# A change to a kernel

A Trainium2 kernel in raw Bass. Each change is traced through the code before it is run; then its result is given, and at the end why.

## The inputs

From the reference program:

~~~python
kernel_name = 'mk_gps_d2_gnn_r8_1495c2'
~~~

The reference program's inputs, by name, type and shape:

~~~text
x: float32 [6250, 256]
src: int32 [200000]
dst: int32 [200000]
edge_type_8: int32 [200000]
node_type_4: int32 [6250]
L0_gnn_k_linears: float32 [4, 256, 256]
L0_gnn_q_linears: float32 [4, 256, 256]
L0_gnn_v_linears: float32 [4, 256, 256]
L0_gnn_a_linears: float32 [4, 256, 256]
L0_gnn_relation_att: float32 [8, 4, 64, 64]
L0_gnn_relation_msg: float32 [8, 4, 64, 64]
L0_gnn_relation_pri: float32 [8, 4]
L0_gnn_skip: float32 [4]
L0_mix_Wqkv: float32 [1536, 256]
L0_mix_Wout: float32 [256, 512]
L0_mix_bout: float32 [256]
L0_ffn_attention_mask: float32 [8, 1, 1, 512]
L0_ffn_wr: float32 [256, 1]
L0_ffn_br: float32 [1]
L0_ffn_w1: float32 [256, 1024]
L0_ffn_b1: float32 [1024]
L0_ffn_w2: float32 [1024, 256]
L0_ffn_b2: float32 [256]
L1_gnn_W1: float32 [256, 64]
L1_gnn_b1: float32 [64]
L1_gnn_g1: float32 [64]
L1_gnn_be1: float32 [64]
L1_gnn_W2: float32 [64, 2]
L1_gnn_b2: float32 [2]
L1_gnn_g2: float32 [2]
L1_gnn_be2: float32 [2]
L1_gnn_Wd: float32 [2, 256]
L1_gnn_bd: float32 [256]
L1_mix_w_norm1: float32 [256]
L1_mix_w_qkv: float32 [256, 768]
L1_mix_w_out: float32 [256, 256]
L1_mix_b_out: float32 [256]
L1_mix_w_norm2: float32 [256]
L1_ffn_Wr: float32 [256, 8]
L1_ffn_br: float32 [8]
L1_ffn_W1: float32 [8, 256, 256]
L1_ffn_b1: float32 [8, 256]
L1_ffn_g1: float32 [8, 256]
L1_ffn_be1: float32 [8, 256]
L1_ffn_m1: float32 [8, 256]
L1_ffn_v1: float32 [8, 256]
L1_ffn_W2: float32 [8, 256, 256]
L1_ffn_b2: float32 [8, 256]
L1_ffn_g2: float32 [8, 256]
L1_ffn_be2: float32 [8, 256]
L1_ffn_m2: float32 [8, 256]
L1_ffn_v2: float32 [8, 256]
L1_ffn_Wo: float32 [8, 256, 256]
L1_ffn_bo: float32 [8, 256]
~~~

## The kernel

This version passes the check below. Parts that the changes do not touch are left out, as marked.

~~~python
from contextlib import ExitStack
import numpy as np
import concourse.bass as bass
from concourse import mybir
F32 = mybir.dt.float32
I32 = mybir.dt.int32
BF16 = mybir.dt.bfloat16
U32 = mybir.dt.uint32
ALU = mybir.AluOpType
ACT = mybir.ActivationFunctionType
AX = mybir.AxisListType
P = 128
N = 6250
# ... lines 14 to 16 left out
NP = NT * P
NB = 50
BW = 126
RB = 13
T = RB * P
G = 8
GROUPS = 208
FULL = E // P
REST = E - FULL * P
NEG = -1.0e30
R, H, DK = 8, 4, 64
C_CNT, C_LAST, C_M, C_EX, C_V = 0, 1, 2, 6, 10
CW = C_V + D
NS = 52
# ... lines 31 to 35 left out
class Chain:
    def __init__(self, eng, sem):
        self.eng, self.sem, self.n, self.base = eng, sem, 0, 0
    def done(self, ins):
        ins.then_inc(self.sem, 1)
        self.n += 1
        return ins
    def settle(self):
        self.eng.wait_ge(self.sem, self.base + self.n)
    def link(self, ins):
        self.done(ins)
        self.settle()
    def enter(self, i, per):
        self.outer, self.per = self.n, per
        self.base, self.n = i * per + self.outer, 0
    def leave(self, count):
        assert self.n == self.per, (self.n, self.per)
        self.base, self.n = 0, self.outer + count * self.per
def wait_alone(eng, gate):
    eng.sem_inc(gate, 1)
def wait_after(eng, sems, i, s, back=0, per=1, less=0):
# ... lines 57 to 60 left out
def wait_count(eng, sem, count):
    if not (isinstance(count, int) and count <= 0):
        eng.wait_ge(sem, count)
# ... lines 64 to 78 left out
def index_tables(nc, sem, bank, c, dram, src, dst, etype, ntype):
    with ExitStack() as ctx:
        def sbt(name, shape, dt=F32):
            return ctx.enter_context(nc.sbuf_tensor(name, shape, dt))
# ... lines 83 to 91 left out
        later = sbt("tiles_later", [P, NB])
# ... lines 93 to 110 left out
        mask = sbt("mask_s", [P, RB, P + 1])
        key = sbt("key", [P, RB])
        cin = sbt("cin", [P, RB])
        cols = sbt("cols_s", [P, T // G, 3, G], F32)
        ends = sbt("ends_s", [P, T // G, 2, G], F32)
# ... lines 116 to 118 left out
        of_type, tri = sbt("of_type", [P, 4]), sbt("earlier", [P, P])
        tiles_i, tiles, first_tile = sbt("tiles_i", [P, 4], I32), sbt("tiles", [P, 4]), sbt("first_tile", [P, 4])
        base, fifty = sbt("base", [P, 4]), sbt("fifty", [P, 1])
        node, at = sbt("node_no", [P, NT]), sbt("at", [P, NT])
        at_i, at_of = sbt("at_i", [P, 3, NT], I32), sbt("at_of", [P, 2, NT])
        kind_f, kind_i = sbt("kind_f", [1, NS]), sbt("kind_i", [1, NS], I32)
        valid, order_f, order_i = sbt("valid", [P, NS]), sbt("order_f", [P, 2, NS]), sbt("order_i", [P, 2, NS], I32)
        place_hot = st[:].rearrange("p b c j -> p (b c j)")[:, 0:NT * P].rearrange("p (t n) -> p t n", n=P)
        tile_hot = cols[:].rearrange("p k c g -> p (k c g)")[:, 0:NT * NS].rearrange("p (t n) -> p t n", n=NS)
        types_cleared, types_in, tri_made, types_counted, types_spread, placed, sorted_, order_ready = (
            sem(x) for x in ("types_cleared", "types_in", "tri_made", "types_counted", "types_spread", "nodes_placed",
# ... lines 130 to 132 left out
        ready, gathered, turned, copied, stored = (sem(x) for x in (
            "step_tiles_ready", "step_rows_gathered", "columns_turned", "columns_copied", "tables_stored"))
        written, low_ready = sem("tile_rows_ready"), sem("low_ready")
        inblock = sem("block_columns_ready")
        block = ctx.enter_context(nc.Block())
        @block.sync
        def _(sp):
# ... lines 140 to 142 left out
            for n, (a, off) in enumerate(((dst, 0), (dst, 1), (src, 0), (etype, 0))):
                sp.dma_start(raw[:, n, 0:12, :], a[off:off + 12 * P * P].rearrange("(b p j) -> p b j", p=P, j=P)).then_inc(loaded, 16)
                rows = FULL - 12 * P
                sp.dma_start(raw[0:rows, n, 12, :],
                             a[off + 12 * P * P:off + FULL * P].rearrange("(p j) -> p j", j=P)).then_inc(loaded, 16)
                sp.dma_start(raw[rows:rows + 1, n, 12, 0:REST - off],
                             a[FULL * P + off:E].rearrange("(a j) -> a j", a=1)).then_inc(loaded, 16)
            last = dst[0:FULL * P].rearrange("(t j) -> t j", j=P)[:, P - 1:P]
            sp.dma_start(prev_i[1:P, 0:1], last[0:P - 1, :], allow_slow_non_contiguous=True).then_inc(loaded, 16)
            for b in range(1, RB):
                rows = min(P, FULL - (b * P - 1))
                sp.dma_start(prev_i[0:rows, b:b + 1], last[b * P - 1:b * P - 1 + rows, :],
                             allow_slow_non_contiguous=True).then_inc(loaded, 16)
# ... lines 156 to 159 left out
            sp.dma_start(dram["order"].rearrange("p a n -> p (a n)"), order_i[:].rearrange("p a n -> p (a n)")).then_inc(stored, 16)
            sp.dma_start(dram["valid"], valid[:]).then_inc(stored, 16)
            sp.dma_start(dram["kinds"].unsqueeze(0), kind_i[:]).then_inc(stored, 16)
            sp.wait_ge(inblock, 1)
            sp.dma_start(dram["rel_rows"].rearrange("(b p) j -> p b j", p=P), rel[:]).then_inc(stored, 16)
# ... lines 165 to 171 stand in the diff
                         cols[:].rearrange("p k c g -> p (k c g)")).then_inc(stored, 16)
            sp.dma_start(dram["ends"].rearrange("p k c g -> p (k c g)"),
# ... lines 174 to 180 stand in the diff
            v.memset(types_i[:], 9).then_inc(types_cleared, 1)
            v.memset(raw[:, 0:2, :, :], N).then_inc(filled, 1)
            v.memset(raw[:, 2:4, :, :], 0).then_inc(filled, 1)
            v.memset(prev_i[:], -1).then_inc(filled, 1)
            v.wait_ge(types_in, 16)
            v.wait_ge(c["ready"], c["n"])
            ch.done(v.tensor_scalar(fifty[:], c["pcol"][:], float(NT), 1.0, ALU.mult, ALU.add))
            ch.link(v.tensor_copy(types[:], types_i[:]))
            ch.done(v.tensor_scalar(node[:], c["iota"][:, 0:NT], fifty[:], None, ALU.add))
            for n in range(4):
                ch.done(v.tensor_scalar(is_type[:, n, :], types[:], float(n), None, ALU.is_equal))
            ch.settle()
            ch.done(v.scalar_tensor_tensor(node[:], types[:], 4.0, node[:], ALU.is_lt, ALU.mult))
            for n in range(4):
                ch.done(v.tensor_tensor_scan(rank[:, n, :], is_type[:, n, :], c["zero"][:, 0:NT], 0.0, ALU.add, ALU.add))
            ch.settle()
            v.tensor_copy(of_type[:], rank[:, :, NT - 1]).then_inc(types_counted, 1)
            v.wait_ge(types_spread, 1)
            ch.link(v.tensor_scalar(tiles_i[:], bank[4][:, 4:8], float(P - 1), None, ALU.add))
            ch.link(v.tensor_scalar(tiles_i[:], tiles_i[:], 7, None, ALU.logical_shift_right))
            ch.link(v.tensor_copy(tiles[:], tiles_i[:]))
            ch.link(v.tensor_tensor_scan(first_tile[:], tiles[:], c["zero"][:, 0:4], 0.0, ALU.add, ALU.add))
# ... lines 203 to 221 left out
            v.tensor_tensor(tile_hot, tile_hot, node[:].unsqueeze(2).broadcast_to([P, NT, NS]), ALU.mult).then_inc(placed, 1)
# ... lines 223 to 243 left out
            v.tensor_reduce(later[:, 0:NB - 1], cmp[:].rearrange("p r b -> p b r"), AX.X, ALU.add).then_inc(counted, 1)
# ... lines 245 to 252 left out
            ch.link(v.tensor_tensor_scan(first[:], wide[:], c["zero"][:, 0:NB], 0.0, ALU.add, ALU.add))
# ... lines 254 to 277 left out
            ch.done(v.tensor_copy(slot_i[:], c["pcol"][:]))
# ... lines 279 to 319 left out
        def _(g):
            g.wait_ge(c["ready"], c["n"])
            g.affine_select(out=tri[:], in_=c["ones"][:], compare_op=ALU.is_gt, fill=0.0, base=0, pattern=[[1, P]],
                            channel_multiplier=-1).then_inc(tri_made, 1)
# ... lines 324 to 326 left out
            for b in range(RB):
                g.indirect_dma_start(out=st[:, b, :, :].rearrange("p c j -> p (c j)"), out_offset=None,
                                     in_=dram["tile_rows"],
                                     in_offset=bass.IndirectOffsetOnAxis(ap=tile_i[:, b:b + 1].bitcast(U32), axis=0)
# ... lines 331 to 353 left out
    ident = sb("ident", [P, P])
# ... lines 355 to 357 left out
    pcol = sb("pcol", [P, 1])
# ... lines 359 to 361 left out
    zero = sb("zero", [P, 512])
# ... lines 363 to 365 left out
        def _(g):
            g.memset(ident[:], 0.0).then_inc(made, 1)
            g.iota(iota_i[:], pattern=[[1, P]], base=0, channel_multiplier=0).then_inc(made, 1)
            g.iota(pcol_i[:], pattern=[[0, 1]], base=0, channel_multiplier=1).then_inc(made, 1)
            g.iota(tile_no_i[:], pattern=[[P, RB]], base=0, channel_multiplier=1).then_inc(made, 1)
            g.wait_ge(made, 4)
            g.affine_select(out=ident[:], in_=ident[:], compare_op=ALU.not_equal, fill=1.0, base=0,
                            pattern=[[-1, P]], channel_multiplier=1).then_inc(ready, 1)
        @block.vector
        def _(v):
            v.wait_ge(made, 4)
            v.tensor_copy(iota[:], iota_i[:]).then_inc(ready, 1)
            v.tensor_copy(pcol[:], pcol_i[:]).then_inc(ready, 1)
            v.tensor_copy(tile_no[:], tile_no_i[:]).then_inc(ready, 1)
            v.memset(ones[:], 1.0).then_inc(ready, 1)
            v.memset(zero[:], 0.0).then_inc(ready, 1)
    return dict(ident=ident, iota=iota, pcol=pcol, tile_no=tile_no, ones=ones, zero=zero, ready=ready, n=6)
LT = 5
def layernorm_turned(nc, sem, name, bank, c, x_dram, xt, xn_dram=None):
    with ExitStack() as ctx:
        def sbt(nm, shape, dt=F32):
            return ctx.enter_context(nc.sbuf_tensor(f"{name}_{nm}", shape, dt))
# ... lines 388 to 397 left out
        x_in, stats_made, var_ready, sd_ready, rs_ready, xn_ready, turned, taken, stored = (
            pair(n) for n in ("x_in", "stats", "var", "sd", "rs", "xn", "turned", "taken", "stored"))
        eps_ready = sem(f"{name}_eps")
        gate = sem(f"{name}_gate")
        block = ctx.enter_context(nc.Block())
        rows = x_dram.rearrange("(g t p) d -> g p t d", p=P, t=LT)
        @block.sync
        def _(sp):
            with sp.Fori(0, groups // 2) as i:
                for s in range(2):
                    sp.wait_ge(xn_ready[s], i * LT)
                    sp.dma_start(x[:, s], rows[bass.ds(i * 2 + s, 1)].rearrange("g p t d -> (g p) t d")
                                 ).then_inc(x_in[s], 16)
        @block.gpsimd
        def _(g):
            if xn_dram is not None:
                out = xn_dram.rearrange("(g t p) d -> g p t d", p=P, t=LT)
                with g.Fori(0, groups // 2) as i:
                    for s in range(2):
                        g.wait_ge(xn_ready[s], i * LT + LT)
                        g.dma_start(out[bass.ds(i * 2 + s, 1)].rearrange("g p t d -> (g p) t d"), xn[:, s]
                                    ).then_inc(stored[s], 16)
                for s in range(2):
                    g.wait_ge(stored[s], groups // 2 * 16)
# ... lines 422 to 454 left out
        def _(a):
            a.wait_ge(eps_ready, 1)
            with a.Fori(0, groups // 2) as i:
                for s in range(2):
                    a.wait_ge(var_ready[s], i * LT + LT)
                    a.wait_ge(rs_ready[s], i)
                    a.activation(sd[:, s, :], mv[:, s, :, 1], ACT.Sqrt, bias=eps[:]).then_inc(sd_ready[s], 1)
        @block.tensor
        def _(t):
            with t.Fori(0, groups // 2) as i:
                for s in range(2):
                    t.wait_ge(taken[s], i * 6)
                    for n in range(LT):
                        t.wait_ge(xn_ready[s], i * LT + n + 1)
                        for cc in range(2):
                            ins = t.transpose(bank[3 * s + n // 2][:, (n % 2) * D + cc * P:(n % 2) * D + (cc + 1) * P],
                                              xn[:, s, n, cc * P:(cc + 1) * P], c["ident"][:])
                    ins.then_inc(turned[s], 1)
# ... lines 473 to 477 left out
        def sbt(nm, shape, dt=F32):
            return ctx.enter_context(nc.sbuf_tensor(f"nt_{nm}", shape, dt))
        def sems(*names):
            return (sem(f"nt_{n}") for n in names)
        order, kinds, valid = sbt("order", [P, 2, NS], I32), sbt("kinds", [1, NS], I32), sbt("valid", [P, NS])
# ... lines 483 to 506 left out
        order_in, w_in, wm_in, zeroed, w_turned, w_made, wm_turned, wo_turned, wm_ready = sems(
            "order_in", "w_in", "wm_in", "zeroed", "w_turned", "w_made", "wm_turned", "wo_turned", "wm_ready")
# ... lines 509 to 519 left out
        q_stored, stored = ([sem(f"nt_{n}{s}") for s in range(2)] for n in ("q_stored", "stored"))
        LOADS = 6 + 1 + 8
        block = ctx.enter_context(nc.Block())
# ... lines 523 to 846 left out
def attention_edges(nc, sem, psum, bank, c, dram):
    CHUNK = 16
    with ExitStack() as ctx:
        def sbt(nm, shape, dt=F32):
            return ctx.enter_context(nc.sbuf_tensor(f"ae_{nm}", shape, dt))
# ... lines 852 to 863 left out
        fwd = sbt("fwd", [G * H, P])
        mx = sbt("max", [G * H, P])
        diff = sbt("diff", [G * H, P])
        step_sums = sbt("step_sums", [P, PACK, CW])
        blocks = step_sums[0:1].rearrange("p m n -> p (m n)")[:, 0:T // 2].bitcast(I32)
# ... lines 869 to 873 left out
        rows_in, loaded, gathered, node_hot, expanded, scored, turned = (
            slots(n) for n in ("rows_in", "loaded", "gathered", "node_hot", "expanded", "scored", "turned"))
        maxed, back, exps, weighted, edge_hot, marked = (
            slots(n) for n in ("maxed", "back", "exps", "weighted", "edge_hot", "marked"))
        multiplied, swept, edge_far = slots("multiplied"), slots("swept"), slots("edge_far")
        factors = slots("factors")
        sum_made, sum_added, sum_copied = (sem(f"ae_{n}") for n in ("sum_made", "sum_added", "sum_copied"))
        carry_stored, acc_stored, gate = sem("ae_carry_stored"), sem("ae_acc_stored"), sem("ae_gate")
        t_gate = sem("ae_tensor_gate")
        chunk_in, index_ready, col_ready = (sem(f"ae_{n}") for n in ("chunk_in", "index_ready", "col_ready"))
        block = ctx.enter_context(nc.Block())
# ... lines 885 to 995 left out
            v.tensor_scalar(less_p[:], c["pcol"][:], -1.0, None, ALU.mult).then_inc(place_ready, 1)
# ... lines 997 to 1010 left out
        def _(a):
# ... lines 1012 to 1029 left out
            def mark(i, s):
                wait_after(a, scored, i, s)
                a.wait_ge(col_ready, i * SLOTS + s + 1)
                a.activation(kv[:, s, :, KC + C_LAST], col[:, s, 1, :], ACT.Copy).then_inc(marked[s], 1)
                a.activation(kv[:, s, :, KC + C_CNT], c["ones"][:, 0:G], ACT.Copy).then_inc(marked[s], 1)
# ... lines 1035 to 1052 left out
            def columns(i, s):
# ... lines 1054 to 1057 left out
                a.activation(col[:, s], in_chunk(k, slice(1, 3)), ACT.Copy).then_inc(col_ready, 1)
            def nodes(i, s):
                wait_after(a, rows_in, i, s, per=16)
# ... lines 1061 to 1068 left out
        def _(t):
# ... lines 1070 to 1079 left out
            def turn(i, s):
# ... lines 1081 to 1083 left out
                t.transpose(bank[6][0:G * H, 0:P], sc[:, s, :], c["ident"][:]).then_inc(turned[s], 1)
            def turn_back(i, s):
# ... lines 1086 to 1090 left out
                t.transpose(bank[6][:, P:P + G * H], mx[:], c["ident"][0:G * H, 0:G * H]).then_inc(back[s], 1)
            def total(i, s):
# ... lines 1093 to 1097 left out
                for n in range(G):
# ... lines 1099 to 1101 left out
                    ins = t.matmul(bank[4 + m % 2][:, 0:CW], ohs[:, n, :], kv[:, s, n, KC:2 * D],
# ... lines 1103 to 1106 left out
            t.wait_ge(packed_ready, 1)
            in_turns(t, GROUPS, SLOTS, ((2, look_up), (0, turn), (-1, total), (0, turn_back), (2, expand)))
BIG = float(1 << 24)
TOP = NB * BW - 1
def merge_carried(nc, sem, psum, bank, c, dram):
# ... lines 1112 to 1239 stand in the diff
            return ctx.enter_context(nc.sbuf_tensor(f"aa_{nm}", shape, dt))
        def sems(*names):
            return (sem(f"aa_{n}") for n in names)
        S = 8
        order, kinds = sbt("order", [P, 2, NS], I32), sbt("kinds", [1, NS], I32)
# ... lines 1245 to 1248 left out
        rows = sbt("rows", [P, S, CW])
# ... lines 1250 to 1256 left out
        order_in, w_in, sg_ready, wa_ready, agg_ready, turned, aggt_ready, made, out_ready, zeroed = sems(
            "order_in", "w_in", "sg_ready", "wa_ready", "agg_ready", "turned", "aggt_ready", "made", "out_ready", "zeroed")
        bounded, inverted, biased, cnt_in, sd_ready, dinv_ready = sems(
            "bounded", "inverted", "biased", "cnt_in", "sd_ready", "dinv_ready")
        rows_in, xr_in, xs_in, stored = ([sem(f"aa_{n}{s}") for s in range(S)] for n in ("rows_in", "xr_in", "xs_in", "stored"))
        block = ctx.enter_context(nc.Block())
        @block.sync
        def _(sp):
# ... lines 1265 to 1270 left out
            for j in range(NS):
# ... lines 1272 to 1275 left out
                if j == S - 1:
                    sp.dma_start(cnt[:], dram["sums"].rearrange("(t p) n -> p t n", p=P)[:, :, C_CNT],
                                 allow_slow_non_contiguous=True).then_inc(cnt_in, 16)
                    sp.dma_start(x_out[N:N + P, :], c["zero"][:, 0:D]).then_inc(zeroed, 16)
                    sp.dma_start(x_out[N + P:NP, :], c["zero"][0:NP - N - P, 0:D]).then_inc(zeroed, 16)
            sp.wait_ge(zeroed, 32)
        @block.gpsimd
        def _(g):
            def gather(j):
                wait_count(g, agg_ready, j - S + 1)
                g.indirect_dma_start(out=rows[:, j % S, :], out_offset=None, in_=dram["sums"],
                                     in_offset=bass.IndirectOffsetOnAxis(ap=order[:, 0, j:j + 1].bitcast(U32), axis=0)
                                     ).then_inc(rows_in[j % S], 16)
            def store(j):
                g.wait_ge(out_ready, j + 1)
                g.indirect_dma_start(out=x_out, in_=y[:, j % S, :], in_offset=None,
                                     out_offset=bass.IndirectOffsetOnAxis(ap=order[:, 1, j:j + 1].bitcast(U32), axis=0),
                                     bounds_check=N - 1, oob_is_err=False).then_inc(stored[j % S], 16)
# ... lines 1294 to 1302 left out
        def _(a):
            a.wait_ge(w_in, 64)
            a.activation(sg[:], skip[:], ACT.Sigmoid).then_inc(sg_ready, 1)
            for j in range(NS):
                a.wait_ge(turned, j + 1)
                wait_count(a, made, j - S + 1)
                a.activation(aggt[:, j % S].rearrange("p c n -> p (c n)"), bank[j % 4][:, 0:D], ACT.Copy).then_inc(aggt_ready, 1)
            a.wait_ge(cnt_in, 16)
            a.activation(dinv[:], cnt[:], ACT.Sqrt, bias=c["ones"][:, 0:1]).then_inc(sd_ready, 1)
# ... lines 1312 to 1379 left out
def routed_ffn(nc, sem, psum, bank, c, xt, w, dram, x_in, xn_in, x_out):
# ... lines 1381 to 1383 left out
    with ExitStack() as ctx:
        def sbt(nm, shape, dt=F32):
            return ctx.enter_context(nc.sbuf_tensor(f"rf_{nm}", shape, dt))
        def sems(*names):
            return (sem(f"rf_{n}") for n in names)
# ... lines 1389 to 1391 left out
        wcol, node = sbt("wcol", [P, NT]), sbt("node", [P, NT])
# ... lines 1393 to 1396 left out
        keys = sbt("keys", [P, 2, NT])
# ... lines 1398 to 1400 left out
        tri = sbt("tri", [P, P])
        before, tot, coef, more = sbt("before", [P, NT]), sbt("tot", [P, NT]), sbt("coef", [P, NT]), sbt("more", [P, 1])
# ... lines 1403 to 1406 left out
        router_in, w1_in, w2_in, scored, dve, iota_made, tri_made = sems(
            "router_in", "w1_in", "w2_in", "scored", "dve", "iota_made", "tri_made")
# ... lines 1409 to 1413 left out
        block = ctx.enter_context(nc.Block())
# ... lines 1415 to 1430 left out
        def _(g):
            g.iota(tile_i[:], pattern=[[P, NT]], base=0, channel_multiplier=1).then_inc(iota_made, 1)
            g.affine_select(out=tri[:], in_=c["ones"][:], compare_op=ALU.is_gt, fill=0.0, base=0, pattern=[[1, P]],
                            channel_multiplier=-1).then_inc(tri_made, 1)
            for k in range(NT):
                s = k % S
                g.wait_ge(out_ready, k + 1)
                g.dma_start(x_out[k * P:(k + 1) * P, :], o[:, s, :]).then_inc(slot_out[s], 16)
            for s in range(S):
                g.wait_ge(slot_out[s], NT // S * 16)
# ... lines 1441 to 1551 left out
                ch.link(v.tensor_tensor_scan(coef[:], tot[:], c["zero"][:, 0:NT], 0.0, ALU.add, ALU.add))
# ... lines 1553 to 1603 left out
        def sbt(nm, shape, dt=F32):
            return ctx.enter_context(nc.sbuf_tensor(f"lp_{nm}", shape, dt))
# ... lines 1606 to 1619 left out
        x_in, stats_made, var_ready, sd_ready, rs_ready, xn_ready, turned, taken, stored = (
            pair(n) for n in ("x_in", "stats", "var", "sd", "rs", "xn", "turned", "taken", "stored"))
        squared, y_made, y_ready, y_stored = (pair(n) for n in ("squared", "y_made", "y_ready", "y_stored"))
        eps_ready, w_in, rms_ready, rms_done = (sem(f"lp_{n}") for n in ("eps", "w_in", "rms_ready", "rms_done"))
        gate = sem("lp_gate")
        block = ctx.enter_context(nc.Block())
        rows = x_dram.rearrange("(g t p) d -> g p t d", p=P, t=LT)
        @block.sync
        def _(sp):
            sp.dma_start(wf[:], w1.rearrange("(c p) n -> p c n", p=P)).then_inc(w_in, 16)
            def load(i, s):
                wait_after(sp, xn_ready, i, s, 2, per=LT)
                sp.dma_start(x[:, s], rows[i * 2 + s]).then_inc(x_in[s], 16)
            spelled_out(groups, 2, ((0, load),))
# ... lines 1634 to 1736 left out
        def sbt(nm, shape, dt=F32):
            return ctx.enter_context(nc.sbuf_tensor(f"g1_{nm}", shape, dt))
        def sems(*names):
            return (sem(f"g1_{n}") for n in names)
# ... lines 1741 to 1745 left out
        row = sbt("row", [P, S, G, W])
        ends = sbt("ends", [P, GROUPS, 2, G])
# ... lines 1748 to 1751 left out
        blocks = sbt("blocks", [1, T // 2], I32)
        packed_f, packed = sbt("packed_f", [1, T // G]), sbt("packed", [1, T // G], I32)
        zrow = sbt("zrow", [NP - NB * BW, W])
# ... lines 1755 to 1759 left out
        node, valid = sbt("node_i", [P, NT], I32), sbt("valid", [P, NT])
# ... lines 1761 to 1770 left out
        blocks_in, cleared, added, stored, gate = sems("blocks_in", "cleared", "added", "stored", "gate")
# ... lines 1772 to 1774 left out
        w_ready, xs_ready, projected, z_ready, v_ready, exped, pos, both, k_ready, summed = sems(
            "w_ready", "xs_ready", "projected", "z_ready", "v_ready", "exped", "pos", "both", "k_ready", "summed")
        kvd_ready, joined, kvm_ready = sems("kvd_ready", "joined", "kvm_ready")
        dens, q_ready, q_turned, qt_ready, mixed, h_ready, ss_ready, sd_ready, roots, biased, partial, scaled, o_ready = sems(
            "dens", "q_ready", "q_turned", "qt_ready", "mixed", "h_ready", "ss_ready", "sd_ready", "roots", "biased",
            "partial", "scaled", "o_ready")
        x_loaded, xn_loaded, o_stored = pair("x_loaded"), pair("xn_loaded"), pair("o_stored")
        block = ctx.enter_context(nc.Block())
# ... lines 1783 to 2042 left out
        def sbt(nm, shape, dt=F32):
            return ctx.enter_context(nc.sbuf_tensor(f"{name}_{nm}", shape, dt))
        def sems(*names):
            return (sem(f"{name}_{n}") for n in names)
# ... lines 2047 to 2049 left out
        node, valid = sbt("node_i", [P, NT], I32), sbt("valid", [P, NT])
        part, mu, sd, eps = sbt("part", [P, W]), sbt("mu", [P, W]), sbt("sd", [P, W]), sbt("eps", [P, 1])
        w_in, dve, iota_made, part_ready, mean_made, var_ready, sd_ready, out_ready, stored = sems(
            "w_in", "dve", "iota_made", "part_ready", "mean_made", "var_ready", "sd_ready", "out_ready", "stored")
        on_chip = w_next is None
        loads = 5 - 2 * on_chip + (w_next is not None)
        block = ctx.enter_context(nc.Block())
        @block.sync
        def _(sp):
            if not on_chip:
                sp.dma_start(h[:], sums_in.rearrange("(t p) n -> p t n", p=P)).then_inc(w_in, 16)
                sp.dma_start(o[:], own.rearrange("(t p) n -> p t n", p=P)).then_inc(w_in, 16)
            for n, x in enumerate(w):
                sp.dma_start(vec[:, n, :], x.unsqueeze(0).broadcast_to([P, W])).then_inc(w_in, 16)
            if w_next is not None:
                sp.dma_start(wnx[:].rearrange("p a b -> p (a b)"),
                             w_next.rearrange("a b -> (a b)").unsqueeze(0).broadcast_to([P, W * 2])).then_inc(w_in, 16)
        @block.gpsimd
        def _(g):
            g.iota(node[:], pattern=[[P, NT]], base=0, channel_multiplier=1).then_inc(iota_made, 1)
        @block.tensor
        def _(t):
            for n in range(2):
                t.wait_ge(part_ready, n + 1)
                t.matmul(bank[0][:, 0:W], c["ones"][:], part[:], start=True, stop=True).then_inc(mean_made, 1)
        @block.scalar
        def _(a):
            a.wait_ge(var_ready, 1)
            a.activation(sd[:], part[:], ACT.Sqrt, bias=eps[:]).then_inc(sd_ready, 1)
# ... lines 2079 to 2119 left out
        def sbt(nm, shape, dt=F32):
            return ctx.enter_context(nc.sbuf_tensor(f"{name}_{nm}", shape, dt))
# ... lines 2122 to 2134 left out
        x_in, added, stored = ([sem(f"{name}_{n}{s}") for s in range(3)] for n in ("x_in", "added", "stored"))
        eps_ready, w_in, gate = (sem(f"{name}_{n}") for n in ("eps", "w_in", "gate"))
        block = ctx.enter_context(nc.Block())
        rows = r_dram.rearrange("(g t p) d -> g p t d", p=P, t=LT)
        out = x_out.rearrange("(g t p) d -> g p t d", p=P, t=LT)
        @block.sync
        def _(sp):
            for n in range(2):
                sp.dma_start(vec[:, n, :], w_graph[n].unsqueeze(0).broadcast_to([P, D])).then_inc(w_in, 16)
            def load(i, s):
                k = i * 2 + s
                wait_after(sp, xn_ready, i, s, 3, per=LT)
                wait_count(sp, stored[k % 3], k // 3 * 16)
                sp.dma_start(x[:, k % 3], rows[k]).then_inc(x_in[k % 3], 16)
            spelled_out(groups, 2, ((0, load),))
        @block.gpsimd
        def _(g):
            def store(i, s):
                k = i * 2 + s
                g.wait_ge(added[k % 3], (k // 3 + 1) * 2 * LT)
                g.dma_start(out[k], x[:, k % 3]).then_inc(stored[k % 3], 16)
            spelled_out(groups, 2, ((0, store),))
            for s in range(3):
                g.wait_ge(stored[s], (groups - s + 2) // 3 * 16)
# ... lines 2159 to 2228 left out
        def sbt(nm, shape, dt=F32):
            return ctx.enter_context(nc.sbuf_tensor(f"gn_{nm}", shape, dt))
        def sems(*names):
            return (sem(f"gn_{n}") for n in names)
        ends = sbt("ends", [P, GROUPS, 2, G])
# ... lines 2234 to 2414 left out
NE = 8
EPS_EXP = 1e-3
def expert_mixture(nc, sem, psum, bank, c, xt, w, x_in, out):
    with ExitStack() as ctx:
        def sbt(nm, shape, dt=F32):
            return ctx.enter_context(nc.sbuf_tensor(f"em_{nm}", shape, dt))
        def sems(*names):
            return (sem(f"em_{n}") for n in names)
# ... lines 2423 to 2459 left out
        def _(g):
            with g.Fori(0, NI - 1) as i:
                g.wait_ge(y_added, i * 2 * NE + 2 * NE)
                g.dma_start(out[bass.ds(i * 2 * P, 2 * P), :].rearrange("(t p) d -> p t d", p=P), o[:]).then_inc(stored, 16)
            g.wait_ge(y_added, NI * 2 * NE)
            g.dma_start(out[(NT - 2) * P:N, :], o[0:ROW_LAST, 0, :]).then_inc(stored, 16)
            g.wait_ge(stored, 16 * NI)
# ... lines 2467 to 2542 left out
        def _(v):
# ... lines 2544 to 2559 left out
            v.tensor_tensor(we[:], we[:], top[:].unsqueeze(2).broadcast_to([P, NT, NE]), ALU.subtract).then_inc(centred, 1)
# ... lines 2561 to 2565 left out
            with v.Fori(0, NI) as i:
# ... lines 2567 to 2589 left out
                ch.leave(NI)
def stage(build, nc, *args):
    taken = []
    def sem(name):
        taken.append(nc.alloc_semaphore(name=name))
        return taken[-1]
# ... lines 2596 to 2599 left out
def graph_network(nc, args, out):
    def scratch(name, shape, dt=F32):
        return nc.dram_tensor(name, shape, dt).ap()
    L0 = {k[3:]: v for k, v in args.items() if k.startswith("L0_")}
    L1 = {k[3:]: v for k, v in args.items() if k.startswith("L1_")}
    gnn0, mix0, ffn0 = ({k[4:]: v for k, v in L0.items() if k.startswith(g)} for g in ("gnn_", "mix_", "ffn_"))
# ... lines 2606 to 2612 stand in the diff
        kinds=scratch("tile_types", (NS,), I32), x_sorted=scratch("x_sorted", (NS * P, D)),
        xt_kept=scratch("xt_kept", (P, 2, NS * P)), low=scratch("source_places", (T, P), BF16), pair_sums=scratch("pair_sums", (T, P)),
        narrow=scratch("narrow_sums", (2, NP)))
    x1, x2, x3 = (scratch(f"x{n + 1}", (NP, D)) for n in range(3))
    xn1, xn2 = scratch("xn1", (NP, D)), scratch("xn2", (NP, D))
    r3, y1, s1 = scratch("r3", (NP, D)), scratch("y1", (NP, HID)), scratch("s1", (NP, HID))
    with ExitStack() as ctx:
        def sb(name, shape, dt=F32):
            return ctx.enter_context(nc.sbuf_tensor(name, shape, dt))
        psum = ctx.enter_context(nc.psum_tensor("psum", [P, 8, 512], F32))
        bank = [psum[:, b, :] for b in range(8)]
# ... lines 2624 to 2628 left out
        stage(node_tables, nc, psum, bank, c, dram, args["x"], dict(
# ... lines 2630 to 2664 left out
~~~

## The check

Each version is built for the chip and then run in the instruction-level simulator with its race detector on. The run must end, and the outputs must be finite and agree with the reference within bounds. A version can fail by a data race, a semaphore race, a deadlock, NaN or inf, wrong values, a read of memory that it has not written, or a refusal by the build. The simulator fills memory that was never written with NaN and refuses most reads of bytes that still belong to an earlier tile.

## Change 1, to the kernel above

~~~diff
--- before.py
+++ after.py
@@ -165,7 +165,8 @@
             for b in range(RB):
                 sp.dma_start(dram["mask"][b * P:(b + 1) * P, :, :],
                              mask[:, b, :].unsqueeze(1).broadcast_to([P, H, P + 1])).then_inc(stored, 16)
-            sp.dma_start(dram["keys"].rearrange("(b p) -> p b", p=P), key[:], allow_slow_non_contiguous=True).then_inc(stored, 16)
+            sp.dma_start(dram["keys"][0:T].rearrange("(b p) -> p b", p=P), key[:], allow_slow_non_contiguous=True).then_inc(stored, 16)
+            sp.dma_start(dram["keys"][T:T + P].unsqueeze(0), c["zero"][0:1, 0:P]).then_inc(stored, 16)
             sp.dma_start(dram["blocks"].rearrange("(b p) -> p b", p=P), blk_i[:], allow_slow_non_contiguous=True).then_inc(stored, 16)
             sp.wait_ge(copied, RB)
             sp.dma_start(dram["cols"].rearrange("p k c g -> p (k c g)"),
@@ -174,7 +175,7 @@
                          ends[:].rearrange("p k c g -> p (k c g)")).then_inc(stored, 16)
             sp.wait_ge(low_ready, 1)
             sp.dma_start(dram["low"].rearrange("(b p) j -> p b j", p=P), low[:]).then_inc(stored, 16)
-            sp.wait_ge(stored, 16 * (9 + RB))
+            sp.wait_ge(stored, 16 * (10 + RB))
         @block.vector
         def _(v):
             ch = Chain(v, dve)
@@ -1112,128 +1113,155 @@
     with ExitStack() as ctx:
         def sbt(nm, shape, dt=F32):
             return ctx.enter_context(nc.sbuf_tensor(f"mc_{nm}", shape, dt))
-        row = sbt("row", [P, CW])
-        keyc, keyr = sbt("keyc", [P, 1]), sbt("keyr", [P, P])
-        eq, pen, tri, up = sbt("eq", [P, P]), sbt("pen", [P, P]), sbt("tri", [P, P]), sbt("up", [P, P])
-        later, valid, gi_f, si_f = sbt("later", [P, 1]), sbt("valid", [P, 1]), sbt("gi_f", [P, 1]), sbt("si_f", [P, 1])
-        gi, si = sbt("gi", [P, 1], I32), sbt("si", [P, 1], I32)
-        off, meff, mt, x4 = sbt("off", [P, 1]), sbt("meff", [P, H]), sbt("mt", [H, P]), sbt("x4", [P, H, P])
-        ms, dw, w = sbt("ms", [P, H]), sbt("dw", [P, H]), sbt("w", [P, H])
-        node, mm, mn = sbt("node", [P, CW]), sbt("mm", [P, H]), sbt("mn", [P, H])
-        dab, ab, add = sbt("dab", [P, 2, H]), sbt("ab", [P, 2, H]), sbt("add", [P, CW])
+        def sems(*names):
+            return (sem(f"mc_{n}") for n in names)
+        rows, node, tot = sbt("rows", [P, RB, CW]), sbt("node", [P, RB, CW]), sbt("tot", [P, RB, CW])
+        keyc, keyn, keyr = sbt("keyc", [P, RB]), sbt("keyn", [P, RB]), sbt("keyr", [P, T])
+        key4, ends = sbt("key4", [H, T]), sbt("ends", [H, T + 1])
+        fwd, mx = sbt("fwd", [H, T]), sbt("max", [H, T])
+        eq, chain_hot = sbt("eq", [P, RB, P]), sbt("chain_hot", [P, RB, P])
+        valid, more, gi_f, si_f = (sbt(n, [P, RB]) for n in ("valid", "more", "gi_f", "si_f"))
+        gi, si = sbt("gi", [P, RB], I32), sbt("si", [P, RB], I32)
+        final_p, before = sbt("final_p", [P, 1]), sbt("before", [P, RB])
+        off, off_n = sbt("off", [P, RB]), sbt("off_n", [P, RB])
+        meff, ms, dw, w = (sbt(n, [P, RB, H]) for n in ("meff", "ms", "dw", "w"))
+        mm, mn = sbt("mm", [P, RB, H]), sbt("mn", [P, RB, H])
+        dab, ab = sbt("dab", [P, 2, RB, H]), sbt("ab", [P, 2, RB, H])
         zrow = sbt("zrow", [NP - NB * BW, CW])
-        (rows_in, keys_in, zeroed, zstored, dve, indexed, node_in, merged, scattered, tri_made) = (
-            sem(f"mc_{n}") for n in ("rows_in", "keys_in", "zeroed", "zstored", "dve", "indexed", "node_in", "merged",
-                                     "scattered", "tri_made"))
-        m_ready, m_turned, mt_ready, m_spread, dw_ready, w_ready, scaled, added, dab_ready, ab_ready = (
-            sem(f"mc_{n}") for n in ("m_ready", "m_turned", "mt_ready", "m_spread", "dw_ready", "w_ready", "scaled",
-                                     "added", "dab_ready", "ab_ready"))
-        gate = sem("mc_gate")
+        keys_in, next_in, spread_in, four_in, zeroed, zstored, dve, indexed, node_in = sems(
+            "keys_in", "next_in", "spread_in", "four_in", "zeroed", "zstored", "dve", "indexed", "node_in")
+        m_ready, m_turned, swept, m_back, dw_ready, w_ready, scaled, hots_ready = sems(
+            "m_ready", "m_turned", "swept", "m_back", "dw_ready", "w_ready", "scaled", "hots_ready")
+        dab_ready, ab_ready, added, kept, merged, scattered = sems(
+            "dab_ready", "ab_ready", "added", "kept", "merged", "scattered")
+        CUTS = (0, 4, 8, RB)
+        rows_in = [sem(f"mc_rows_in{n}") for n in range(3)]
         block = ctx.enter_context(nc.Block())
         assert T == GROUPS * G
+        def heads(x, a, b):
+            return x[:, a:b, C_V:CW].rearrange("p b (h d) -> p b h d", h=H)
+        def over_heads(x, a, b):
+            return x[:, a:b].unsqueeze(3).broadcast_to([P, b - a, H, DK])
         @block.sync
         def _(sp):
+            sp.dma_start(keyc[:], dram["keys"][0:T].rearrange("(b p) -> p b", p=P), allow_slow_non_contiguous=True).then_inc(keys_in, 16)
+            sp.dma_start(key4[:], dram["keys"][0:T].unsqueeze(0).broadcast_to([H, T])).then_inc(four_in, 16)
+            for n in range(3):
+                a, b = CUTS[n], CUTS[n + 1]
+                sp.dma_start(rows[:, a:b], dram["carry"][a * P:b * P, :].rearrange("(b p) n -> p b n", p=P)).then_inc(rows_in[n], 16)
+            sp.dma_start(keyn[:], dram["keys"][1:T + 1].rearrange("(b p) -> p b", p=P), allow_slow_non_contiguous=True).then_inc(next_in, 16)
+            sp.dma_start(keyr[:], dram["keys"][0:T].unsqueeze(0).broadcast_to([P, T])).then_inc(spread_in, 16)
             sp.wait_ge(zeroed, 1)
             sp.dma_start(dram["sums"][NB * BW:NP, :], zrow[:]).then_inc(zstored, 16)
             sp.wait_ge(zstored, 16)
-            with sp.Fori(0, RB) as b:
-                sp.wait_ge(merged, b)
-                sp.dma_start(row[:], dram["carry"][bass.ds(b * P, P), :]).then_inc(rows_in, 16)
-                sp.dma_start(keyc[:], dram["keys"][bass.ds(b * P, P)].unsqueeze(1), allow_slow_non_contiguous=True
-                             ).then_inc(keys_in, 16)
-                sp.dma_start(keyr[:], dram["keys"][bass.ds(b * P, P)].unsqueeze(0).broadcast_to([P, P])
-                             ).then_inc(keys_in, 16)
         @block.gpsimd
         def _(g):
-            g.memset(pen[:], 1.0).then_inc(tri_made, 1)
-            g.wait_ge(tri_made, 1)
-            g.affine_select(out=tri[:], in_=pen[:], compare_op=ALU.is_gt, fill=0.0, base=0, pattern=[[1, P]],
-                            channel_multiplier=-1).then_inc(tri_made, 1)
             g.memset(zrow[:], 0.0).then_inc(zeroed, 1)
-            with g.Fori(0, RB) as b:
-                g.wait_ge(indexed, b + 1)
-                g.wait_ge(scattered, b * 16)
-                wait_alone(g, gate)
-                g.indirect_dma_start(out=node[:], out_offset=None, in_=dram["sums"],
-                                     in_offset=bass.IndirectOffsetOnAxis(ap=gi[:].bitcast(U32), axis=0)).then_inc(node_in, 16)
-                g.wait_ge(merged, b + 1)
-                wait_alone(g, gate)
-                g.indirect_dma_start(out=dram["sums"], in_=add[:], in_offset=None,
-                                     out_offset=bass.IndirectOffsetOnAxis(ap=si[:].bitcast(U32), axis=0),
-                                     bounds_check=TOP, oob_is_err=False).then_inc(scattered, 16)
+            g.wait_ge(indexed, 1)
+            for b in range(RB):
+                g.indirect_dma_start(out=node[:, b, :], out_offset=None, in_=dram["sums"],
+                                     in_offset=bass.IndirectOffsetOnAxis(ap=gi[:, b:b + 1].bitcast(U32), axis=0)).then_inc(node_in, 16)
+            for n in range(3):
+                g.wait_ge(merged, n + 1)
+                for b in range(CUTS[n], CUTS[n + 1]):
+                    g.indirect_dma_start(out=dram["sums"], in_=node[:, b, :], in_offset=None,
+                                         out_offset=bass.IndirectOffsetOnAxis(ap=si[:, b:b + 1].bitcast(U32), axis=0),
+                                         bounds_check=TOP, oob_is_err=False).then_inc(scattered, 16)
             g.wait_ge(scattered, RB * 16)
+        @block.scalar
+        def _(a):
+            a.wait_ge(dw_ready, 1)
+            a.activation(w[:], dw[:], ACT.Exp).then_inc(w_ready, 1)
+            a.wait_ge(dab_ready, 2)
+            a.activation(ab[:], dab[:], ACT.Exp).then_inc(ab_ready, 1)
+            for b in range(RB):
+                a.wait_ge(added, b + 1)
+                a.activation(tot[:, b, :], bank[5 + b % 2][:, 0:CW], ACT.Copy).then_inc(kept, 1)
         @block.vector
         def _(v):
             ch = Chain(v, dve)
-            v.wait_ge(tri_made, 2)
-            with v.Fori(0, RB) as b:
-                ch.enter(b, 23)
-                v.wait_ge(keys_in, b * 32 + 32)
-                v.wait_ge(scattered, b * 16)
-                ch.done(v.tensor_scalar(eq[:], keyr[:], keyc[:], None, ALU.is_equal))
-                ch.link(v.tensor_scalar(valid[:], keyc[:], 0.0, None, ALU.is_ge))
-                ch.done(v.tensor_scalar(pen[:], eq[:], -1.0, -NEG, ALU.add, ALU.mult))
-                ch.done(v.tensor_tensor(up[:], eq[:], tri[:], ALU.mult))
-                ch.done(v.scalar_tensor_tensor(gi_f[:], keyc[:], float(-TOP), valid[:], ALU.add, ALU.mult))
-                ch.link(v.tensor_scalar(si_f[:], valid[:], -BIG, BIG, ALU.mult, ALU.add))
-                ch.done(v.tensor_scalar(gi[:], gi_f[:], float(TOP), None, ALU.add))
-                ch.link(v.tensor_reduce(later[:], up[:], AX.X, ALU.max))
-                ch.link(v.scalar_tensor_tensor(si_f[:], later[:], BIG, si_f[:], ALU.mult, ALU.max))
-                v.tensor_scalar(si[:], si_f[:], keyc[:], 0.0, ALU.add, ALU.max).then_inc(indexed, 1)
-                v.wait_ge(rows_in, b * 16 + 16)
-                ch.link(v.tensor_scalar(off[:], row[:, C_LAST:C_LAST + 1], -1.0, -NEG, ALU.add, ALU.mult))
-                v.tensor_scalar(meff[:], row[:, C_M:C_EX], off[:], None, ALU.add).then_inc(m_ready, 1)
-                v.wait_ge(m_turned, b + 1)
-                v.tensor_copy(mt[:], bank[0][0:H, 0:P]).then_inc(mt_ready, 1)
-                v.wait_ge(m_spread, b + 1)
-                ch.link(v.tensor_tensor(x4[:], bank[1].rearrange("p (h n) -> p h n", h=H),
-                                        pen[:].unsqueeze(1).broadcast_to([P, H, P]), ALU.add))
-                ch.link(v.tensor_reduce(ms[:], x4[:], AX.X, ALU.max))
-                v.wait_ge(m_ready, b + 1)
-                v.tensor_tensor(dw[:], meff[:], ms[:], ALU.subtract).then_inc(dw_ready, 1)
-                v.wait_ge(w_ready, b + 1)
-                v.tensor_tensor(row[:, C_EX:C_V], row[:, C_EX:C_V], w[:], ALU.mult).then_inc(scaled, 1)
-                rv = row[:, C_V:CW].rearrange("p (h d) -> p h d", h=H)
-                v.tensor_tensor(rv, rv, w[:].unsqueeze(2).broadcast_to([P, H, DK]), ALU.mult).then_inc(scaled, 1)
-                v.wait_ge(node_in, b * 16 + 16)
-                ch.link(v.tensor_scalar(off[:], node[:, C_LAST:C_LAST + 1], -1.0, -NEG, ALU.add, ALU.mult))
-                ch.link(v.tensor_scalar(mm[:], node[:, C_M:C_EX], off[:], None, ALU.add))
-                ch.link(v.tensor_tensor(mn[:], mm[:], ms[:], ALU.max))
-                ch.done(v.tensor_copy(node[:, C_M:C_EX], mn[:]))
-                v.tensor_tensor(dab[:, 0, :], mm[:], mn[:], ALU.subtract).then_inc(dab_ready, 1)
-                v.tensor_tensor(dab[:, 1, :], ms[:], mn[:], ALU.subtract).then_inc(dab_ready, 1)
-                v.wait_ge(ab_ready, b + 1)
-                v.wait_ge(added, b + 1)
-                nv, av = (x[:, C_V:CW].rearrange("p (h d) -> p h d", h=H) for x in (node, add))
-                sv = bank[2][:, C_V:CW].rearrange("p (h d) -> p h d", h=H)
-                ch.done(v.tensor_tensor(node[:, C_EX:C_V], node[:, C_EX:C_V], ab[:, 0, :], ALU.mult))
-                ch.done(v.tensor_tensor(nv, nv, ab[:, 0, :].unsqueeze(2).broadcast_to([P, H, DK]), ALU.mult))
-                ch.done(v.tensor_tensor(add[:, C_EX:C_V], bank[2][:, C_EX:C_V], ab[:, 1, :], ALU.mult))
-                ch.done(v.tensor_tensor(av, sv, ab[:, 1, :].unsqueeze(2).broadcast_to([P, H, DK]), ALU.mult))
-                ch.done(v.tensor_copy(add[:, C_CNT:C_CNT + 1], bank[2][:, C_CNT:C_CNT + 1]))
-                ch.link(v.memset(add[:, C_LAST:C_EX], 0.0))
-                ch.link(v.tensor_tensor(add[:], add[:], node[:], ALU.add))
-                v.tensor_scalar(add[:, C_LAST:C_LAST + 1], add[:, C_LAST:C_LAST + 1], 1.0, None, ALU.min).then_inc(merged, 1)
-                ch.leave(RB)
-        @block.scalar
-        def _(a):
-            with a.Fori(0, RB) as b:
-                a.wait_ge(dw_ready, b + 1)
-                a.activation(w[:], dw[:], ACT.Exp).then_inc(w_ready, 1)
-                a.wait_ge(dab_ready, b * 2 + 2)
-                a.activation(ab[:], dab[:], ACT.Exp).then_inc(ab_ready, 1)
+            v.wait_ge(keys_in, 16)
+            ch.done(v.tensor_scalar(final_p[:], c["pcol"][:], float(P - 1), None, ALU.is_equal))
+            ch.link(v.tensor_scalar(valid[:], keyc[:], 0.0, None, ALU.is_ge))
+            ch.link(v.scalar_tensor_tensor(gi_f[:], keyc[:], float(-TOP), valid[:], ALU.add, ALU.mult))
+            v.tensor_scalar(gi[:], gi_f[:], float(TOP), None, ALU.add).then_inc(indexed, 1)
+            v.wait_ge(four_in, 16)
+            ch.done(v.memset(ends[:, 0:1], NEG))
+            ch.done(v.memset(ends[:, T:T + 1], NEG))
+            ch.link(v.tensor_tensor(ends[:, 1:T], key4[:, 1:T], key4[:, 0:T - 1], ALU.not_equal))
+            ch.done(v.tensor_scalar(ends[:, 1:T], ends[:, 1:T], NEG, None, ALU.mult))
+            for n in range(3):
+                a, b = CUTS[n], CUTS[n + 1]
+                v.wait_ge(rows_in[n], 16)
+                ch.link(v.tensor_scalar(off[:, a:b], rows[:, a:b, C_LAST], -1.0, -NEG, ALU.add, ALU.mult))
+                v.tensor_tensor(meff[:, a:b], rows[:, a:b, C_M:C_EX], off[:, a:b].unsqueeze(2).broadcast_to([P, b - a, H]), ALU.add
+                                ).then_inc(m_ready, 1)
+            v.wait_ge(next_in, 16)
+            ch.done(v.tensor_scalar(si_f[:], valid[:], -BIG, BIG, ALU.mult, ALU.add))
+            ch.link(v.tensor_tensor(more[:], keyc[:], keyn[:], ALU.is_equal))
+            ch.link(v.scalar_tensor_tensor(si_f[:], more[:], BIG, si_f[:], ALU.mult, ALU.max))
+            ch.link(v.tensor_tensor(si_f[:], si_f[:], keyc[:], ALU.add))
+            ch.done(v.tensor_scalar(si[:], si_f[:], 0.0, None, ALU.max))
+            ch.done(v.tensor_scalar(before[:], keyc[:], 7.0, final_p[:], ALU.add, ALU.mult))
+            ch.settle()
+            ch.link(v.tensor_scalar(before[:], before[:], -7.0, None, ALU.add))
+            v.wait_ge(m_turned, RB)
+            all4 = psum[0:H].rearrange("p b n -> p (b n)")[:, 0:T]
+            ch.link(v.tensor_tensor_scan(fwd[:], ends[:, 0:T], all4, NEG, ALU.add, ALU.max))
+            v.tensor_tensor_scan(mx[:, ::-1], ends[:, 1:T + 1][:, ::-1], fwd[:, ::-1], NEG, ALU.add, ALU.max).then_inc(swept, 1)
+            v.wait_ge(spread_in, 16)
+            for b in range(RB):
+                r = keyr[:, b * P:(b + 1) * P]
+                ins = v.tensor_scalar(eq[:, b, :], r, keyc[:, b:b + 1], None, ALU.is_equal)
+                if b:
+                    ch.done(ins)
+                    ins = v.tensor_scalar(chain_hot[:, b, :], r, before[:, b - 1:b], None, ALU.is_equal)
+                ins.then_inc(hots_ready, 1)
+            v.wait_ge(m_back, 1)
+            ch.link(v.tensor_copy(ms[:].rearrange("p b h -> p (b h)"), bank[4][:, 0:RB * H]))
+            v.tensor_tensor(dw[:], meff[:], ms[:], ALU.subtract).then_inc(dw_ready, 1)
+            v.wait_ge(w_ready, 1)
+            for n in range(3):
+                a, b = CUTS[n], CUTS[n + 1]
+                ch.link(v.tensor_tensor(rows[:, a:b, C_EX:C_V], rows[:, a:b, C_EX:C_V], w[:, a:b], ALU.mult))
+                v.tensor_tensor(heads(rows, a, b), heads(rows, a, b), over_heads(w, a, b), ALU.mult).then_inc(scaled, 1)
+            v.wait_ge(node_in, RB * 16)
+            ch.link(v.tensor_scalar(off_n[:], node[:, :, C_LAST], -1.0, -NEG, ALU.add, ALU.mult))
+            ch.link(v.tensor_tensor(mm[:], node[:, :, C_M:C_EX], off_n[:].unsqueeze(2).broadcast_to([P, RB, H]), ALU.add))
+            ch.link(v.tensor_tensor(mn[:], mm[:], ms[:], ALU.max))
+            v.tensor_tensor(dab[:, 0], mm[:], mn[:], ALU.subtract).then_inc(dab_ready, 1)
+            v.tensor_tensor(dab[:, 1], ms[:], mn[:], ALU.subtract).then_inc(dab_ready, 1)
+            v.wait_ge(ab_ready, 1)
+            for n in range(3):
+                a, b = CUTS[n], CUTS[n + 1]
+                ch.done(v.tensor_tensor(heads(node, a, b), heads(node, a, b), over_heads(ab[:, 0], a, b), ALU.mult))
+                ch.done(v.tensor_tensor(node[:, a:b, C_EX:C_V], node[:, a:b, C_EX:C_V], ab[:, 0, a:b], ALU.mult))
+                v.wait_ge(kept, b)
+                ch.done(v.tensor_tensor(heads(rows, a, b), heads(tot, a, b), over_heads(ab[:, 1], a, b), ALU.mult))
+                ch.done(v.tensor_tensor(rows[:, a:b, C_EX:C_V], tot[:, a:b, C_EX:C_V], ab[:, 1, a:b], ALU.mult))
+                ch.done(v.tensor_tensor(node[:, a:b, C_CNT], node[:, a:b, C_CNT], tot[:, a:b, C_CNT], ALU.add))
+                ch.settle()
+                v.tensor_tensor(node[:, a:b, C_EX:CW], node[:, a:b, C_EX:CW], rows[:, a:b, C_EX:CW], ALU.add).then_inc(merged, 1)
         @block.tensor
         def _(t):
-            with t.Fori(0, RB) as b:
-                t.wait_ge(m_ready, b + 1)
-                t.transpose(bank[0][0:H, 0:P], meff[:], c["ident"][:]).then_inc(m_turned, 1)
-                t.wait_ge(mt_ready, b + 1)
-                for h in range(H):
-                    ins = t.matmul(bank[1][:, h * P:(h + 1) * P], c["ident"][0:H, h:h + 1].broadcast_to([H, P]), mt[:],
-                                   start=True, stop=True)
-                ins.then_inc(m_spread, 1)
-                t.wait_ge(scaled, b * 2 + 2)
-                t.matmul(bank[2][:, 0:CW], eq[:], row[:], start=True, stop=True).then_inc(added, 1)
+            for b in range(RB):
+                n = sum(b >= x for x in CUTS[1:3])
+                t.wait_ge(m_ready, n + 1)
+                t.transpose(bank[b // 4][0:H, b % 4 * P:(b % 4 + 1) * P], meff[:, b, :], c["ident"][:]).then_inc(m_turned, 1)
+            t.wait_ge(swept, 1)
+            for b in range(RB):
+                ins = t.transpose(bank[4][:, b * H:(b + 1) * H], mx[:, b * P:(b + 1) * P], c["ident"][0:H, 0:H])
+            ins.then_inc(m_back, 1)
+            for b in range(RB):
+                n = sum(b >= x for x in CUTS[1:3])
+                t.wait_ge(hots_ready, b + 1)
+                t.wait_ge(scaled, n + 1)
+                wait_count(t, kept, b - 1)
+                ins = t.matmul(bank[5 + b % 2][:, 0:CW], eq[:, b, :], rows[:, b, :], start=True, stop=b == 0)
+                if b:
+                    t.wait_ge(kept, b)
+                    ins = t.matmul(bank[5 + b % 2][:, 0:CW], chain_hot[:, b, :], tot[:, b - 1, :], start=False, stop=True)
+                ins.then_inc(added, 1)
 def after_attention(nc, sem, psum, bank, c, wmix, w, dram, x_out, dinv):
     with ExitStack() as ctx:
         def sbt(nm, shape, dt=F32):
@@ -2606,7 +2634,7 @@
     gnn1, mix1, ffn1 = ({k[4:]: v for k, v in L1.items() if k.startswith(g)} for g in ("gnn_", "mix_", "ffn_"))
     dram = dict(
         tile_rows=scratch("tile_rows", (T, 5 * P)), rel_rows=scratch("rel_rows", (T, P)),
-        mask=scratch("run_ends", (T, H, P + 1)), keys=scratch("carry_keys", (T,)), blocks=scratch("step_blocks", (T,), I32),
+        mask=scratch("run_ends", (T, H, P + 1)), keys=scratch("carry_keys", (T + P,)), blocks=scratch("step_blocks", (T,), I32),
         cols=scratch("edge_columns", (P, T // G, 3, G)), ends=scratch("edge_ends", (P, T // G, 2, G)), table=scratch("edge_table", (R * N, 2 * D)),
         q=scratch("queries", (NP, D)), sums=scratch("node_sums", (NP, CW)), carry=scratch("carried", (T, CW)),
         order=scratch("node_order", (P, 2, NS), I32), valid=scratch("valid_nodes", (P, NS)),
~~~

### Trace

1. Hunks in order.
   - `index_tables` sync: the `keys` store now targets `[0:T]`. One more DMA writes `[T:T+P]` from `c["zero"]`, and the final wait on `stored` moves from 9+RB to 10+RB.
   - `merge_carried`: the 13-trip `Fori` becomes straight code over RB=13 blocks. The main buffers are now `rows/node/tot/keyc/keyn/keyr/key4/ends/fwd/mx/eq/chain_hot`. PSUM banks 0-3 hold the turned maxima, 4 the turned-back maxima, 5 and 6 the sums. The semaphores are replaced.
   - `graph_network`: the `keys` scratch becomes T+P floats.

2. Store count. Exactly one DMA is added and the constant rises by one, so 16*(10+RB) is still the full total. The source `[1,128]` matches the destination `[1,128]`. `c["zero"]` is memset in the constants' block.

3. Reads of `keys`. `keyn` reads `[1:T+1]`, so its last element is keys[T], now written as 0. `keyc`, `key4` and `keyr` read `[0:T]`. Each load has its own semaphore and each is waited for at 16. Other readers of `dram["keys"]` would be in lines left out.

4. Space per partition. `rows`, `node` and `tot` are 13*266*4 = 13832 B each, 41496 together. `keyr/key4/ends/fwd/mx` take about 33284, `eq` and `chain_hot` 13312, `zrow` 1064, and the small ones under 3 KiB. About 92 KB stands against roughly 208 KiB. The shared buffers are partly unseen, but the margin is wide.

5. Vector prologue. `final_p` and `valid` are settled by the link, then `gi_f` is linked, and `gi` increments `indexed` to 1. The two edge memsets of `ends` and the compare are settled together. The multiply by NEG is covered by the next link. For invalid keys gi = 0+TOP = 6299, inside `sums`.

6. Maxima into PSUM. `CUTS` gives a:b = 0:4, 4:8, 8:13. For b=0 n=0, for b=5 n=1, for b=12 n=2, and the transposes wait for `m_ready` 1, 2, 3. They write bank b//4, columns b%4*128: b=12 is bank 3, columns 0:128. `all4` takes 1664 columns, 3*512+128, exactly what was written. The vector engine waits for `m_turned` 13 before reading, so no bank is shared in time. The scan has a single PSUM input, which the Trainium skill's PSUM page allows for a VectorE instruction.

7. Scan values. Forward: state = max(state + ends[i], meff[i]). ends is NEG at 0 and where the key changes, else -0. Backward uses ends[i+1] on `fwd`, with ends[T]=NEG. Inside a run the additions are exact, so ms >= meff and w <= 1. Leakage from a neighbour is near -1e30, beneath any live maximum. Sums near -2e30 stay finite. Does this need equal keys to be adjacent? The edges are handled in dst order by `index_tables`, so equal keys should be adjacent, though the lines that set `key` are left out.

8. Maxima back. The tensor engine waits for `swept`, then 13 transposes fill bank 4 columns 0:52. The last one increments `m_back`, and matmuls complete in order. `ms` is copied under a link. `dw` reads `meff`, whose own increments go to `m_ready`, and the old `wait_ge(m_ready, ...)` is gone. Is this read ordered? `wait_ge(m_turned, RB)` follows transposes that waited for all three `m_ready`, so it is.

9. Hot matrices. For b >= 1 `eq[b]` signals only `dve`, and `hots_ready` comes from `chain_hot[b]`. Could the matmul read an unfinished `eq[b]`? The matmul also waits for `scaled` >= n+1. The first `scaled` instruction is issued after a `ch.link` that waits for every `ch.done`, all twelve `eq` included. For b=0 the increment sits on `eq` itself.

10. Chain sums. `before` is the key at partition 127 and -7 elsewhere. `chain_hot[:, b]` at row 127 marks the columns whose key equals block b-1's last key. The second matmul adds tot[127, b-1], the total so far of that run. The other rows are zero times finite values. Raw C_M columns are summed too, still finite. Total at the last row of a run spanning blocks: complete.

11. Banks 5 and 6. b=0: bank 5, start and stop. b=1: bank 6 start, then wait `kept` 1, then accumulate. b=2: waits `kept` 1 (bank 5 copied out), starts in bank 5, waits `kept` 2, accumulates. b=12: waits 11, then 12. The scalar engine reads block b only after `added` b+1, while the tensor engine starts only the other bank. No collision, and no second group opens in a bank.

12. Scalar order: `w`, then `ab` after `dab_ready` 2, then the copies. The vector engine reaches `dab` after `w_ready`, `scaled` and `node_in`, none of which needs `kept`. The gathers need only `indexed`. No cycle exists.

13. Final merge. `wait_ge(kept, b)` at 4, 8, 13 precedes the writes to `rows`. kept=4 means matmuls 0-3 have read them and had seen `scaled` 1. The five `done` results are settled before the last addition, which increments `merged`. `si` is settled there too. The four-dimensional operands have three free dimensions, matching the three 3-D patterns of the tensor_tensor layout. C_M is no longer updated in `node`, but each node is now merged once. C_LAST was unchanged by the old merge too, since zero was added to it. Whether a later stage reads C_M from `sums` is in left-out lines.

14. Scatter indices. An invalid key, or `more`=1, gives about 2^24, beyond TOP and dropped. Each live key has one final row, so the thirteen unordered scatters touch distinct rows. All gathers finished before (`node_in` 208). `after_attention.store` likewise issues scatters without waiting between them. That alone does not prove the order, but the disjoint rows do.

15. Zero rows. Formerly the load DMAs came after `zstored`. Now the store to sums[6300:6400] can overlap the gathers in time. Gathered indices are at most 6299 and scatter is bounded by TOP=6299, so the bytes are disjoint. A detector that took whole-tensor extents would object. Yet `after_attention` stores x_out[N:] beside its scatters into x_out and passes. That case has a bounds check, which the gather lacks, so some risk stays.

16. Weighing. No fault is found in waits, banks, shapes or arithmetic. The riskiest new accesses are `eq[b]` in the matmul, closed by the `ch.link` before `scaled`, and the gather beside the zero-row store, closed by the index range from `float(TOP)`. The expectation is a pass, with some doubt over unseen readers of `keys` and C_M.

Verdict before the run: it passes the check (chance of passing: 80 in 100).

### Result

The version passed the check. It also gave the right result on a Trainium2 chip.

## Why change 1 passed

A near version deadlocked:

~~~text
DeadlockException: Deadlock detected!
simulate(): machine quiescent with 5 timeline(s) still parked — deadlock:
  The program has branches, so an instruction said to be still to come may never run.
  Core 0: SP is stuck at I-14518 (DMACopy, kernel.py:1155): mc_zeroed (Sem106) is 0 and must be >= 1. Nothing found on this core adds to it under that name.
  Core 0: PL is stuck at I-14885 (EventSemaphore, just after kernel.py:1166): barrier_Pool_Activation_PE_DVE_SP_gather (Sem96) is 3 and must be >= 4. SP I-14882 (Drain, just after kernel.py:1155) would add 1, but comes 2 instructions after I-14518, where SP is stuck; 128 more instructions would add to it.
[cut]
~~~

From that version to this one:

~~~diff
--- before.py
+++ after.py
@@ -1157,4 +1157,5 @@
         @block.gpsimd
         def _(g):
+            g.memset(zrow[:], 0.0).then_inc(zeroed, 1)
             g.wait_ge(indexed, 1)
             for b in range(RB):
~~~

The rule comes from the code. In `merge_carried` the sync engine stops at `sp.wait_ge(zeroed, 1)` before it stores `zrow` to the tail of `sums`. Only `g.memset(zrow[:], 0.0).then_inc(zeroed, 1)` adds to that semaphore. The rewrite removed the `pen` and `tri` set-up that stood beside this line but kept the line itself, now first on its queue. So the wait can be met, and `zrow` holds zeros before the store.

The near version lacks exactly this line. Its message says that `mc_zeroed` is 0 and must be >= 1, that SP is stuck at I-14518, and that nothing found adds to the semaphore. The Pool engine is parked at the gather barrier, at 3 of 4, because SP's Drain I-14882, which would add 1, comes after the stuck copy. The SP loads issued earlier let the merge run, so the hang shows only at the zero-row store and the block's end.

Part of the remaining order holds by `wait_count(t, kept, b - 1)` and `t.wait_ge(kept, b)` for banks 5 and 6, by `v.wait_ge(m_turned, RB)` for banks 0 to 3, and by `g.wait_ge(merged, n + 1)` before each group of scatters.

The trace in hindsight. The forecast was right. Steps 6, 9, 11 and 13 decided it. Step 12's "No cycle exists" lists the other queues' waits and never pairs `zeroed` with its memset; the conclusion holds here, but that check was missing, and the near version fails just there. Step 13 is incomplete: the old merge also applied `ALU.min` with 1.0 to C_LAST after adding zero, so "unchanged" needs values of at most 1. Recounted and right: 13832 and 41496 bytes, `node_in` 208, columns 0:52, waits 11 and 12 at b=12. The result settles the doubts of step 15 about the zero-row store beside the gathers and, for these inputs, those about adjacent keys and later readers of C_M. Steps 3, 7 and 13 rested partly on left-out lines.

To carry over. When a block is rewritten and neighbouring set-up lines are deleted, pair every remaining wait, such as `sp.wait_ge(zeroed, 1)`, with the instruction that increments that semaphore. Do so for the small side tasks as well as for the main chain.
